# A change to a kernel

A Trainium2 kernel in raw Bass. Each change is traced through the code before it is run; then its result is given, and at the end why.

## The inputs

From the reference program:

~~~python
kernel_name = 'mk_gnn_resnorm_d4_gnn_r32_e7ddc2'
~~~

The reference program's inputs, by name, type and shape:

~~~text
x: float32 [3125, 96]
src: int32 [50000]
dst: int32 [50000]
edge_attr_32: float32 [50000, 32]
edge_weight: float32 [50000]
L1_gnn_W0: float32 [2, 96, 96]
L1_gnn_b0: float32 [2, 96]
L1_gnn_W1: float32 [2, 96, 96]
L1_gnn_b1: float32 [2, 96]
L1_gnn_W2: float32 [2, 192, 96]
L1_gnn_b2: float32 [2, 96]
L3_gnn_W1_msg: float32 [96, 96]
L3_gnn_W1_edge: float32 [32, 96]
L3_gnn_W1_root: float32 [96, 96]
L3_gnn_b1: float32 [96]
L3_gnn_W2_msg: float32 [96, 96]
L3_gnn_W2_edge: float32 [32, 96]
L3_gnn_W2_root: float32 [96, 96]
L3_gnn_b2: float32 [96]
~~~

## The kernel

This version passes the check below. Parts that the changes do not touch are left out, as marked.

~~~python
from contextlib import ExitStack, contextmanager
import concourse.bass as bass
from concourse import mybir
F32 = mybir.dt.float32
F16 = mybir.dt.float16
BF16 = mybir.dt.bfloat16
I32 = mybir.dt.int32
ALU = mybir.AluOpType
ACT = mybir.ActivationFunctionType
AX = mybir.AxisListType
RMAX = bass.bass_isa.ReduceOp.max
P = 128
N, D, E, DE = 3125, 96, 50000, 32
NB = -(-N // P)
NP = NB * P
TURN = 28
# ... lines 17 to 19 left out
NW = -(-N // (2 * W)) * 2
MORE = -(-T // 8) * 8
CHAINS = 2
STEP = MORE // CHAINS
# ... lines 24 to 28 left out
LANES = 4
# ... lines 30 to 33 left out
GROUP = 4
GROUPS = [(a, min(GROUP, NB - a)) for a in range(0, NB, GROUP)]
NG = len(GROUPS)
ENDS = 5
NEND = NB // ENDS
ROOTS_SAGE = 1 + NEND
# ... lines 40 to 52 left out
BY_ACT = (1, 4, 7, 10, 13, 16, 19, 22)
LIMBS = 4
# ... lines 55 to 58 left out
BY_DVE = tuple(b for b in range(NB) if b not in BY_ACT)
SPLIT_B = 13
EPS = 1e-5
# ... lines 62 to 65 left out
    def sem(name):
        used.append(nc.alloc_semaphore(f"{name}_{tag}"))
        return used[-1]
# ... lines 69 to 76 left out
        self.eng, self.sem, self.n = eng, sem, 0
# ... lines 78 to 81 left out
def carver(at):
    flat, at_byte = at.rearrange("p i n -> p (i n)"), [0]
    def take(name, shape, dtype):
# ... lines 85 to 91 left out
        part = flat[0:shape[0], start:start + count * size // 2]
        part = part if dtype == F16 else part.bitcast(dtype)
# ... lines 94 to 97 left out
def blocks_of(ap):
    return ap.rearrange("p (i f) -> p i f", f=D)
def bc_last(ap, n):
    return ap.unsqueeze(2).to_broadcast([ap.shape[0], ap.shape[1], n])
def square_root(nc, act, m, n, x, blk=slice(0, NB)):
    act.wait_ge(m.var_ready, n)
    nc.scalar.activation(m.sd[:, blk], x[:, blk], ACT.Sqrt).then_inc(m.root_done, 1)
def inverse_root(nc, v, do, m, n, x, blk=slice(0, NB)):
    v.wait_ge(m.root_done, n)
    do(nc.vector.reciprocal(m.sd[:, blk], m.sd[:, blk]))
    do(nc.vector.tensor_tensor(m.nt[:, blk], m.sd[:, blk], m.sd[:, blk], ALU.mult))
    do(nc.vector.tensor_tensor(m.nt[:, blk], m.nt[:, blk], x[:, blk], ALU.mult))
    do(nc.vector.tensor_scalar(m.nt[:, blk], m.nt[:, blk], -0.5, 1.5, ALU.mult, ALU.add))
    do(nc.vector.tensor_tensor(x[:, blk], m.sd[:, blk], m.nt[:, blk], ALU.mult))
def centre(nc, do, m, t, sq, blk):
    do(nc.vector.tensor_reduce(m.st1[:, blk], t[:, blk, :], AX.X, ALU.add))
    do(nc.vector.tensor_scalar(m.st1[:, blk], m.st1[:, blk], 1.0 / D, None, ALU.mult))
# ... lines 115 to 124 stand in the diff
    do(nc.vector.tensor_copy(m.kf[:], k[:, 0:1]))
    do(nc.vector.tensor_scalar(m.kf[:], m.kf[:], 40.0, None, ALU.max))
    do(nc.vector.tensor_scalar(m.kg[:], m.kf[:], -1.0, 254.0 + 13.0, ALU.mult, ALU.add))
    do(nc.vector.tensor_copy(k[:, 0:1], m.kg[:]))
    do(nc.vector.tensor_scalar(scale.bitcast(I32), k[:, 0:1], 23, None, ALU.logical_shift_left))
    do(nc.vector.tensor_scalar(m.kg[:], m.kf[:], 13.0, None, ALU.subtract))
    do(nc.vector.tensor_copy(k[:, 0:1], m.kg[:]))
    do(nc.vector.tensor_scalar(unscale.bitcast(I32), k[:, 0:1], 23, None, ALU.logical_shift_left))
def prepare(nc, m, d):
    with stage(nc, "prepare") as (c, sem):
        sb = carver(m.at[:])
# ... lines 136 to 178 left out
        offr, keys, turned = sem("offsets_read"), sem("slot_keys"), sem("keys_turned")
# ... lines 180 to 208 left out
        def _(v):
# ... lines 210 to 235 left out
            for k in range(TN):
                if k >= 2:
                    v.wait_ge(free, k - 1)
                for out, part, n in ((onehi, hi16, HIGH), (onelo, lo16, LOW)):
                    lanes = part[:, k * TURN:(k + 1) * TURN].rearrange("p (g j) -> p g j", j=LANES)
                    shape = [P, TURN // LANES, n, LANES]
# ... lines 242 to 248 left out
            nc.vector.tensor_scalar(m.dinv[:], m.deg[:], 1.0, None, ALU.add).then_inc(m.var_ready, 1)
            inverse_root(nc, v, do, m, 1, m.dinv[:])
            v.sem_inc(degs, 1)
# ... lines 252 to 340 left out
            v.wait_ge(turned, 1)
# ... lines 342 to 344 left out
        def _(a):
            a.wait_ge(iotas, 3)
            nc.scalar.activation(m.row4[:], bc_last(rowi[:, 0:KEYS], LANES), ACT.Copy).then_inc(spread4, 1)
            square_root(nc, a, m, 1, m.dinv[:])
        @b.tensor
        def _(pe):
# ... lines 351 to 376 left out
            mm.then_inc(turned, 1)
def build_counts(nc, m, d):
    with stage(nc, "build") as (c, sem):
        sb = lambda n, s, t: c.enter_context(nc.sbuf_tensor(n, s, t))
        CH, RING, LEAD, PAIRS = 2 * LANES, 3, 2, 8
        FIXED, CHUNKS = NW // CH, SLOTS // CH
# ... lines 383 to 387 left out
        cleared, largest = sem("spare_columns_cleared"), sem("largest_attribute")
        onehot, product = sem("onehot_chunks"), sem("slot_products")
        copied, added = sem("pairs_copied"), [sem("first_chain_added"), sem("second_chain_added")]
# ... lines 391 to 393 left out
        def _(g):
            nc.gpsimd.memset(m.at[:, :, NW * W:NP], 0.0).then_inc(cleared, 1)
            nc.gpsimd.partition_all_reduce(m.eall_max[:], m.emax[:], P, RMAX).then_inc(largest, 1)
            g.wait_ge(largest, 1)
# ... lines 398 to 405 left out
        def _(a):
            for n in range(SLOTS // 2):
                a.wait_ge(product, 2 * n + 2)
                pair = m.ps[:, n % 8, :].rearrange("p (a k) -> p a k", a=2)[:, :, 0:KEYS]
                if n < NW // 2:
                    nc.scalar.activation(m.at[:, :, 2 * W * n:2 * W * (n + 1)].rearrange("p i (a w) -> p i a w", w=W),
                                         pair.rearrange("p a (i w) -> p i a w", w=W), ACT.Copy).then_inc(copied, 1)
                else:
# ... lines 414 to 417 left out
                    nc.scalar.activation(counts[:, q % PAIRS, :, :], pair, ACT.Copy).then_inc(copied, 1)
        @b.vector
        def _(v):
            nc.vector.memset(blank[:], 0.0).then_inc(emptied, 1)
            def lanes_of(table, q):
                if q < FIXED:
                    return table[:, CH * q:CH * (q + 1)].rearrange("p (h j) -> p h j", h=2)
                at = LANES * (q - FIXED)
                return table[:, NW:SLOTS].rearrange("p (h j) -> p h j", h=CHAINS)[:, :, at:at + LANES]
            def onehots(q):
                if q >= RING:
                    v.wait_ge(product, CH * (q - RING + 1))
                for out, table, n in ((onekey, m.keyT, KEYS), (oneplace, m.lowT, P)):
                    lanes = lanes_of(table, q).unsqueeze(2).to_broadcast([P, 2, n, LANES])
                    iota = m.row4[:, 0:n, :].unsqueeze(1).to_broadcast([P, 2, n, LANES])
                    made = nc.vector.tensor_tensor(out[:, q % RING], lanes, iota, ALU.is_equal)
                made.then_inc(onehot, 1)
# ... lines 435 to 440 left out
            for j in range(STEP):
                if j % LANES == 0 and FIXED + LEAD + j // LANES < CHUNKS:
                    onehots(FIXED + LEAD + j // LANES)
                if j % CH == 0:
                    n = min(CH, STEP - j)
                    for x in range(CHAINS):
                        at = NW + x * STEP + j
# ... lines 448 to 474 left out
def count_product(nc, m, parts, blk, bank, before=None):
# ... lines 476 to 481 left out
def appnp(nc, m, d):
    with stage(nc, "l0") as (c, sem):
        sb = lambda n, s, t: c.enter_context(nc.sbuf_tensor(n, s, t))
        parts = m.parts
# ... lines 486 to 489 left out
        gm, ga = sb("gm", [P, 1], F32), sb("ga", [P, 1], F32)
        back = sb("back", [P, NB], F32)
        un, scl = sb("un0", [P, 1], F32), sb("scl0", [P, 1], F32)
        chain, mx, amx, ready = sem("l0_chain"), sem("g_max"), sem("g_max_all"), sem("g_parts")
        prod, taken, high = sem("l0_products"), sem("l0_product_taken"), sem("high_part")
        tmp1 = sem("l0_partial")
        deep, normed, highs = sb("squares", [P, ENDS, D], F32), sem("x_normed"), sem("x_high_parts")
# ... lines 497 to 549 left out
        def _(v):
# ... lines 551 to 588 left out
            def split_row(k, r):
                i, nxt = r % NB, 1 - r // NB
                nc.vector.tensor_copy(parts[:, nxt, i, 0:D], t2[:, r % 2, :]).then_inc(high, 1)
                v.wait_ge(high, 2 * NB * k + (r + 1))
                nc.vector.tensor_tensor(parts[:, nxt, i, D:2 * D], t2[:, r % 2, :], parts[:, nxt, i, 0:D],
                                        ALU.subtract).then_inc(ready, 1)
            def norm_start(g):
                blk = slice(g * ENDS, (g + 1) * ENDS)
                centre(nc, do, m, g0, deep[:], blk)
                nc.vector.tensor_scalar(m.st2[:, blk], m.st2[:, blk], 1.0 / D, EPS, ALU.mult,
                                        ALU.add).then_inc(m.var_ready, 1)
# ... lines 600 to 604 left out
            def low_part(g):
                blk = slice(g * ENDS, (g + 1) * ENDS)
                v.wait_ge(normed, g + 1)
                v.wait_ge(highs, g + 1)
# ... lines 609 to 633 left out
        def _(pe):
            pe.sem_inc(taken, NBK)
            with pe.Fori(0, STEPS // 2) as k:
                for r in range(2 * NB):
                    pe.wait_ge(taken, 2 * NB * k + (r + 1))
                    before = (lambda s: pe.wait_ge(ready, 2 * NB * k + (r + s + 1))) if r % NB == 0 else None
                    count_product(nc, m, parts[:, r // NB], r % NB, r % NBK, before).then_inc(prod, 1)
def sage(nc, m, d):
    with stage(nc, "l1") as (c, sem):
        sb = lambda n, s, t: c.enter_context(nc.sbuf_tensor(n, s, t))
# ... lines 644 to 649 left out
        bias = m.w[:, 0:4 * D].rearrange("p (l s f) -> p l s f", l=2, s=2)
# ... lines 651 to 653 left out
        xT, aggT = sb("sage_xT", [D, 2, GROUP * P], F32), spare("aggT", [D, 2, P], F32)
        gmx, gm, ga = sb("gmx1", [P, NEND], F32), sb("gm1", [P, 1], F32), sb("ga1", [P, 1], F32)
        un, scl = sb("un1", [P, 1], F32), sb("scl1", [P, 1], F32)
        wl, chain, wready = sem("sage_weights"), sem("sage_chain"), sem("weights_ready")
        wturned, wtc, wprod, spread = sem("w_turned"), sem("wT_copied"), sem("w_products"), sem("b_spread")
        turned, xcp = sem("x_turned"), sem("xT_copied")
# ... lines 660 to 662 left out
        mx, amx, scales = sem("y_max"), sem("y_max_all"), sem("scale_known")
        highs, ready = sem("y_high_parts"), sem("y_parts")
# ... lines 665 to 668 left out
        def _(sp):
            for l in range(2):
                sp.dma_start(w[:, l, 0, :], d.W1[l]).then_inc(wl, 16)
                sp.dma_start(w[:, l, 1, :], d.W0[l]).then_inc(wl, 16)
                sp.dma_start(w[:, l, 2, :], d.W2[l, 0:D, :]).then_inc(wl, 16)
                sp.dma_start(w[:, l, 3, :], d.W2[l, D:2 * D, :]).then_inc(wl, 16)
                sp.dma_start(b01[:, l, 0:1], d.b1[l].rearrange("(f a) -> f a", a=1), allow_slow_non_contiguous=True).then_inc(wl, 16)
                sp.dma_start(b01[:, l, 1:2], d.b0[l].rearrange("(f a) -> f a", a=1), allow_slow_non_contiguous=True).then_inc(wl, 16)
                sp.dma_start(b2[:, l, :], d.b2[l:l + 1, :].to_broadcast([P, D])).then_inc(wl, 16)
            sp.wait_ge(wl, 14 * 16)
        @b.gpsimd
        def _(g):
            g.wait_ge(mx, 1)
            nc.gpsimd.partition_all_reduce(ga[:], gm[:], P, RMAX).then_inc(amx, 1)
        @b.scalar
        def _(a):
            for layer in range(2):
                back = 1.0 / XSCALE if layer == 0 else un[:]
                roots = ROOTS_SAGE + layer * NEND
                for i in range(NB + 4):
                    n = layer * NB + i
                    if i < NB and i % GROUP == 0:
                        h = layer * NG + i // GROUP
                        cols = GROUPS[i // GROUP][1] * P
                        a.wait_ge(turned, h + 1)
                        if h >= 2:
                            a.wait_ge(outd, layer * NB + i - GROUP if i >= 2 * GROUP else NB * layer - (GROUP - i) // GROUP)
                        nc.scalar.activation(xT[:, h % 2, 0:cols], m.ps[0:D, 3, 0:cols], ACT.Copy).then_inc(xcp, 1)
                    if i < NB:
# ... lines 698 to 700 left out
                        nc.scalar.activation(agg[:, n % 2, :], m.ps[:, n % 3, 0:D], ACT.Copy, scale=back).then_inc(half, 1)
                    if n == 0:
                        a.wait_ge(wturned, 1)
                        nc.scalar.activation(wT[:], m.ps[0:D, 6, 0:4 * D],
                                             ACT.Copy).then_inc(wtc, 1)
                    if 1 <= i <= NB:
# ... lines 707 to 709 left out
                        nc.scalar.activation(aggT[:, (n - 1) % 2, :], m.ps[0:D, 4 + (n - 1) % 2, 0:P],
                                             ACT.Copy).then_inc(aggtc, 1)
# ... lines 712 to 717 left out
                if layer == 0:
                    a.wait_ge(scales, 1)
                    for g in range(NEND):
                        nc.scalar.activation(m.parts[:, 0, ends(g), 0:D], y[:, ends(g), :], ACT.Copy,
                                             scale=scl[:]).then_inc(highs, 1)
        @b.vector
        def _(v):
            do = Chain(v, chain)
            def spread_biases():
                v.wait_ge(wl, 14 * 16)
# ... lines 728 to 731 left out
            def fold_weights():
# ... lines 733 to 739 left out
                v.sem_inc(wready, 1)
            def deviation(g):
# ... lines 742 to 747 left out
                nc.vector.scalar_tensor_tensor(m.st2[:, blk], m.st2[:, blk], 1.0 / (D - 1), m.padcol[:, blk], ALU.mult,
                                               ALU.add).then_inc(m.var_ready, 1)
            spread_biases()
            for layer in range(2):
                back = 1.0 / XSCALE if layer == 0 else un[:]
                roots = ROOTS_SAGE + layer * NEND
                for i in range(NB + 4):
# ... lines 755 to 761 left out
                    if 3 <= i <= NB + 2 and last_of(i - 3):
# ... lines 763 to 766 left out
                        if layer == 0:
                            v.sem_inc(normed, 1)
                            do(nc.vector.tensor_reduce(gmx[:, g:g + 1], y[:, blk, :].rearrange("p i f -> p (i f)"), AX.X,
                                                       ALU.max, apply_absolute_value=True))
                        else:
                            do(nc.vector.tensor_tensor(y[:, blk, :], y[:, blk, :], m.x[:, blk, :], ALU.add))
                            centre(nc, do, m, y, deep[:], blk)
                            nc.vector.tensor_scalar(m.st2[:, blk], m.st2[:, blk], 1.0 / D, EPS, ALU.mult,
                                                    ALU.add).then_inc(m.var_ready, 1)
# ... lines 776 to 780 left out
                    if 2 <= i <= NB + 1:
# ... lines 782 to 784 left out
                        nc.vector.scalar_tensor_tensor(term[:, q % 2, :], bias[:, layer, 1, :], m.deg[:, i - 2:i - 1],
                                                       bias[:, layer, 0, :], ALU.mult, ALU.add).then_inc(biased, 1)
# ... lines 787 to 793 left out
                if layer == 0:
                    nc.vector.tensor_reduce(gm[:], gmx[:], AX.X, ALU.max).then_inc(mx, 1)
                    v.wait_ge(amx, 1)
                    scale_of(nc, do, m, ga[:], scl[:], un[:])
                    v.sem_inc(scales, 1)
                    for g in range(NEND):
                        v.wait_ge(highs, g + 1)
                        nc.vector.scalar_tensor_tensor(m.parts[:, 0, ends(g), D:2 * D], y[:, ends(g), :], scl[:],
                                                       m.parts[:, 0, ends(g), 0:D], ALU.mult,
                                                       ALU.subtract).then_inc(ready, 1)
        @b.tensor
        def _(pe):
            for layer in range(2):
                src = m.x if layer == 0 else y
                for i in range(NB + 2):
                    n = layer * NB + i
                    if i < NB:
                        if i % GROUP == 0:
# ... lines 812 to 814 left out
                            if h >= 1:
                                pe.wait_ge(xcp, h)
                            for j in range(count):
                                tr = nc.tensor.transpose(m.ps[0:D, 3, j * P:(j + 1) * P], src[:, i + j, :], m.ident[:])
                            tr.then_inc(turned, 1)
# ... lines 820 to 824 left out
                        count_product(nc, m, m.parts[:, 0], i, n % 3, parts_made).then_inc(prod, 1)
                    if n == 0:
                        pe.wait_ge(wl, 14 * 16)
                        for l in range(2):
                            for s in range(2):
                                at = (2 * l + s) * D
                                tr = nc.tensor.transpose(m.ps[0:D, 6, at:at + D], w[:, l, s, :], m.ident[0:D, 0:D])
                        tr.then_inc(wturned, 1)
                    if n == 1:
                        pe.wait_ge(wtc, 1)
                        pe.wait_ge(spread, 4)
                        for l in range(2):
                            for s in range(2):
                                at = (2 * l + s) * D
# ... lines 839 to 851 left out
                    if i >= 2:
                        q, h = n - 2, layer * NG + (i - 2) // GROUP
                        off = (i - 2) % GROUP * P
                        pe.wait_ge(xcp, h + 1)
# ... lines 856 to 862 left out
def weighted_sum(nc, m, d):
    with stage(nc, "l2") as (c, sem):
        sb = lambda n, s, t: c.enter_context(nc.sbuf_tensor(n, s, t))
# ... lines 866 to 871 left out
        sums = sb("sums", [P, NB, D], F32)
# ... lines 873 to 877 left out
        eld, wl = sem("edges_loaded3"), sem("conv_weights")
        srcti, srctf = sb("srcti", [P, T], I32), sb("srctf", [P, T], F32)
        srct = sb("srct", [P, T], F16)
        stl, stm, sts = sem("sources_turned_loaded"), sem("sources_centred"), sem("sources_stored")
        rep, rowd = sem("carry_column"), sem("carry_row")
        chain, xst = sem("l2_chain"), sem("x_stored")
        fetched = [sem(f"weights_loaded_{r}") for r in range(R)]
# ... lines 885 to 890 stand in the diff
            rows = d.mt.rearrange("(k p a) -> p k a", p=P, a=NP)
            sp.dma_start(d.xt.rearrange("(i p) f -> p i f", p=P), m.x[:]).then_inc(xst, 16)
# ... lines 893 to 905 left out
        def _(g):
            g.wait_ge(xst, 16)
# ... lines 908 to 913 stand in the diff
            do = Chain(v, chain)
            v.wait_ge(eld, 16)
# ... lines 916 to 922 left out
            do(nc.vector.tensor_scalar(mcol[:], mcol[:], 1.0, BIG, ALU.subtract, ALU.mult))
            nc.vector.tensor_scalar(mrep[:], m.ones[:, 0:D], mcol[:], None, ALU.mult).then_inc(rep, 1)
            do(nc.vector.tensor_tensor(e_end[:], m.rowptr[:], m.deg[:], ALU.add))
            do(nc.vector.tensor_scalar(e_end[:], e_end[:], 1.0, 0.0, ALU.subtract, ALU.max))
            do(nc.vector.tensor_copy(m.endi[:], e_end[:]))
            def stream_of(out, x):
# ... lines 929 to 934 left out
                do(nc.vector.tensor_tensor(out[:], out[:], rem[:], ALU.subtract))
# ... lines 936 to 941 left out
            do(nc.vector.tensor_scalar(m.some[:], m.deg[:], 0.0, None, ALU.is_gt))
            v.wait_ge(stl, 16)
            do(nc.vector.tensor_copy(srctf[:], srcti[:]))
            nc.vector.tensor_scalar(srct[:], srctf[:], -float(MID), None, ALU.add).then_inc(stm, 1)
# ... lines 946 to 951 stand in the diff
            for a, n in CUTS[1::2]:
                nc.vector.tensor_copy(wide[:, a:a + n], m.ps[0:D, a // CW, 0:n]).then_inc(wided_v, 1)
            for g in range(NB // ENDS):
                blk = slice(g * ENDS, (g + 1) * ENDS)
                v.wait_ge(back, g + 1)
# ... lines 957 to 963 stand in the diff
            for k in range(2):
                a.dma_start(m.wmr[:, k, 0:D], d.Wmsg[k]).then_inc(wl, 16)
                a.dma_start(m.wmr[:, k, D:2 * D], d.Wroot[k]).then_inc(wl, 16)
                for l in range(LIMBS):
                    a.dma_start(m.we[l * DE:(l + 1) * DE, k, :], d.Wedge[k]).then_inc(wl, 16)
                a.dma_start(m.bias[:, k, :], d.bias[k].rearrange("(a f) -> a f", a=1).to_broadcast([P, D])).then_inc(wl, 16)
            a.wait_ge(whole, 1)
# ... lines 971 to 977 stand in the diff
                pe.wait_ge(fetched[k % R], 16 * (k // R) + 16)
                if k == NB:
# ... lines 980 to 988 left out
            pe.sem_inc(whole, 1)
# ... lines 990 to 998 left out
                tr.then_inc(back, 1)
class TableSems:
# ... lines 1001 to 1006 stand in the diff
            a, n = GROUPS[g]
            if ready:
                ready(a + n - 1)
            if g >= 2:
                pe.wait_ge(q.xcp, base + g - 1)
            for j in range(n):
                tr = nc.tensor.transpose(m.ps[0:D, 5 + g % 2, j * P:(j + 1) * P], x[:, a + j, :], m.ident[:])
            tr.then_inc(q.turned, 1)
        if g >= 1:
            p, (a, n) = g - 1, GROUPS[g - 1]
# ... lines 1017 to 1055 stand in the diff
        hotv, hota, gapd = sem("onehots_by_vector"), sem("onehots_by_scalar"), sem("gaps")
        used, closed, picked = sem("onehots_used"), sem("picked_terms_added"), sem("rows_picked")
        flipped, seeded = sem("picked_turned_back"), sem("first_maximum_set")
# ... lines 1059 to 1062 left out
        cgd, res, ost = sem("carries_selected"), sem("result"), sem("out_stored")
# ... lines 1064 to 1066 left out
        by_vector, by_scalar = len(BY_DVE), len(BY_ACT)
        @b.sync
        def _(sp):
# ... lines 1070 to 1072 left out
                sp.dma_start(ea[:, k % 2, :, :], limbs[:, k * TURN:(k + 1) * TURN, :]).then_inc(eal[k % 2], 16)
            def store_run(k, h):
                a, n = STORES[h]
# ... lines 1076 to 1083 stand in the diff
                if k + 2 < TN:
                    sp.wait_ge(terms, NEG * k + NEG)
                    load_ea(k + 2)
                sp.wait_ge(ran, TURN * k + TURN)
                store_run(k, 1)
            for r in rst[0] + rst[1]:
# ... lines 1090 to 1102 stand in the diff
                    for j in range(a, a + n):
                        if j > PICKS or k >= 1:
# ... lines 1105 to 1111 left out
                        nc.gpsimd.indirect_dma_start(msg[:, k % 2, j, :], None, d.yt,
# ... lines 1113 to 1122 left out
        def _(a_):
            sources = d.srct.rearrange("(t e) -> t e", e=P)
            def load_sources(k):
                of = sources[k * TURN:k * TURN + PICKS, :]
                a_.dma_start(srcb[:, k % 2, :, :], of.unsqueeze(0).to_broadcast([P, PICKS, P])).then_inc(srcl[k % 2], 16)
            def onehots(k, blocks):
                for b in blocks:
                    n = BY_ACT.index(b)
                    a_.wait_ge(srcl[k % 2], 16 * (k // 2) + 16)
                    if k >= 1:
                        a_.wait_ge(used, NB * (k - 1) + b + 1)
                    nc.scalar.activation(gap[:], srcb[:, k % 2, :, :].rearrange("p i e -> p (i e)"), ACT.Abs,
                                         bias=m.unshift[:, b:b + 1]).then_inc(gapd, 1)
                    a_.wait_ge(gapd, by_scalar * k + n + 1)
                    nc.scalar.activation(hot[:, b, :], gap[:], ACT.Relu, bias=1.0, scale=-1.0).then_inc(hota, 1)
                    a_.wait_ge(hota, by_scalar * k + n + 1)
            def take_rows(k):
                for h in range(PBANKS):
                    a_.wait_ge(closed, PBANKS * k + h + 1)
                    if k >= 1:
                        a_.wait_ge(flipped, PBANKS * (k - 1) + h + 1)
                    nc.scalar.activation(msgT[:, h, :], m.ps[0:D, PBANKS * (k % 2) + h, :], ACT.Copy).then_inc(picked, 1)
            low = [b for b in BY_ACT if b < SPLIT_B]
            high = [b for b in BY_ACT if b >= SPLIT_B]
# ... lines 1147 to 1156 stand in the diff
            take_rows(0)
            for k in range(TN):
                if k + 1 < TN:
                    onehots(k + 1, high)
                if k + 2 < TN:
                    if k + 3 < TN:
                        a_.wait_ge(hotv, by_vector * (k + 2))
                        load_sources(k + 3)
                    onehots(k + 2, low)
                if k + 1 < TN:
# ... lines 1167 to 1175 stand in the diff
            def onehots(k, blocks):
                for b in blocks:
                    v.wait_ge(srcl[k % 2], 16 * (k // 2) + 16)
                    if k >= 1:
                        v.wait_ge(used, NB * (k - 1) + b + 1)
                    nc.vector.tensor_scalar(hot[:, b, :], srcb[:, k % 2, :, :].rearrange("p i e -> p (i e)"),
# ... lines 1182 to 1210 stand in the diff
            v.wait_ge(seeded, 1)
            def add_terms(k, e):
# ... lines 1213 to 1215 left out
                nc.vector.tensor_tensor(msg[:, k % 2, a:a + n, :], msg[:, k % 2, a:a + n, :],
                                        blocks_of(m.ps[:, 3 * PBANKS + e % EBANKS, 0:n * D]),
                                        ALU.add).then_inc(added, 1)
            for k in range(TN):
                made = [(k + 1, b) for b in high if k + 1 < TN], [(k + 2, b) for b in low if k + 2 < TN]
                made = [x for part in made for x in part]
# ... lines 1222 to 1249 left out
            for g, (a, n) in enumerate(GROUPS):
                v.wait_ge(rd, g + 1)
                nc.vector.tensor_tensor(root[:, a:a + n, :], blocks_of(m.ps[:, 2 + g % 2, 0:n * D]),
                                        bc_mid(m.bias[:, layer, :], n), ALU.add).then_inc(rc, 1)
# ... lines 1254 to 1258 left out
            for g in range(NB // ENDS):
                blk = slice(g * ENDS, (g + 1) * ENDS)
                v.wait_ge(cgd, g + 1)
                do(nc.vector.tensor_tensor(cg[:, blk, :], blocks_of(m.ps[:, g, 0:ENDS * D]),
                                           bc_last(m.nocarry[:, blk], D), ALU.add))
            v.wait_ge(rc, NG)
            copied = 0
            for g in range(NB // ENDS):
                blk = slice(g * ENDS, (g + 1) * ENDS)
                v.wait_ge(rgd[g], 16 * ENDS)
                do(nc.vector.tensor_tensor(rg[:, blk, :], rg[:, blk, :], cg[:, blk, :], ALU.max))
                do(nc.vector.tensor_tensor(rg[:, blk, :], rg[:, blk, :], bc_last(some[:, blk], D), ALU.mult))
                do(nc.vector.tensor_tensor(rg[:, blk, :], rg[:, blk, :], root[:, blk, :], ALU.add))
                do(nc.vector.scalar_tensor_tensor(m.y[:, blk, :], rg[:, blk, :], 0.01, rg[:, blk, :], ALU.mult,
                                                  ALU.max))
# ... lines 1274 to 1296 stand in the diff
                else:
                    pe.wait_ge(hotv, by_vector * k + (BY_DVE.index(b) + 1))
                for part in range(2):
                    for h in range(PBANKS):
                        if b == 0 and part == 0 and not first:
                            pe.wait_ge(picked, PBANKS * k + (h + 1 - 2 * PBANKS))
                        mm = nc.tensor.matmul(m.ps[0:D, PBANKS * odd + h, :], parts[:, b, part * D:(part + 1) * D],
                                              hot[:, b, h * QUAD * P:(h + 1) * QUAD * P], start=(b == 0 and part == 0),
                                              stop=False)
                mm.then_inc(used, 1)
            def close(k, odd, half):
                pe.wait_ge(eal[odd], 16 * half + 16)
                for h in range(PBANKS):
                    tiles = ea[:, odd, h * QUAD:(h + 1) * QUAD, :].rearrange("p t e -> p (t e)")
                    nc.tensor.matmul(m.ps[0:D, PBANKS * odd + h, :], wl[:], tiles, start=False,
# ... lines 1312 to 1321 left out
            def edge_terms(k, odd, half, first, e):
# ... lines 1323 to 1328 left out
                for j in range(n):
                    mm = nc.tensor.matmul(m.ps[:, 3 * PBANKS + e % EBANKS, j * D:(j + 1) * D], ea[:, odd, a + j, :], wl[:],
                                          start=True, stop=True)
                mm.then_inc(terms, 1)
            def turn(k, odd, half, first, more):
                done = 0
                for e in range(NEG):
# ... lines 1336 to 1342 left out
                        done = upto
                    elif e == 0:
# ... lines 1345 to 1351 stand in the diff
            close(0, 0, 0)
            turn(0, 0, 0, True, True)
# ... lines 1354 to 1361 left out
            for g, (a, n) in enumerate(GROUPS):
# ... lines 1363 to 1371 left out
            if layer == 0:
# ... lines 1373 to 1380 left out
                pe.wait_ge(seld, NG)
            pe.wait_ge(rc, NG)
# ... lines 1383 to 1392 left out
def program(nc, x, src_s, dst_s, w_s, src_rows, dst_rows, eaT, src_t, W0, b0, W1, b1, W2, b2,
# ... lines 1394 to 1399 left out
    d.Wmsg, d.Wedge, d.Wroot, d.bias = [Wm1, Wm2], [We1, We2], [Wr1, Wr2], [c1, c2]
    d.off = dram("off", [SG * P], I32)
    d.mt = dram("weight_matrix", [MB * P * NP], F32)
    d.xt, d.yt = dram("x_table", [NP, D], F32), dram("y_table", [NP, D], F32)
    d.eas = dram("edge_limbs", [LIMBS, DE, T, P], F16)
    d.run, d.srct = dram("run_max", [EP, D], F32), dram("sources_by_tile", [EP], F16)
    with ExitStack() as c:
        sb = lambda n, s, t: c.enter_context(nc.sbuf_tensor(n, s, t))
        m = Names()
        m.ps = c.enter_context(nc.psum_tensor("ps", [P, 8, 512], F32))
        m.x = sb("x_sb", [P, NB, D], F32)
        m.row, m.row16, m.col = sb("row", [P, P], F32), sb("row16", [P, 256], F16), sb("col", [P, 1], F32)
# ... lines 1412 to 1416 left out
        m.var_ready, m.root_done = c.enter_context(nc.semaphore("variances")), c.enter_context(nc.semaphore("roots"))
        m.st1, m.st2 = sb("st1", [P, NB], F32), sb("st2", [P, NB], F32)
        m.ki, m.kf, m.kg = sb("ki", [P, 1], I32), sb("kf", [P, 1], F32), sb("kg", [P, 1], F32)
        m.emax, m.eall_max = sb("emax", [P, 1], F32), sb("emax_all", [P, 1], F32)
        m.es, m.unes = sb("ea_scale", [P, 1], F32), sb("ea_unscale", [P, 1], F32)
        m.before, m.carried = sb("before", [P, PARTS], F32), sb("carried", [P, PARTS], I32)
        with ExitStack() as with_at:
            m.at = with_at.enter_context(nc.sbuf_tensor("at", [P, NB, NP], F16))
# ... lines 1425 to 1433 left out
            m.parts = with_at.enter_context(nc.sbuf_tensor("parts", [P, 2, NB, 2 * D], F16))
# ... lines 1435 to 1443 left out
        m.xT, m.ytab = sb("xT_sb", [D, NP], F32), sb("ytab", [P, NB, D], F32)
        m.wmr, m.we = sb("w_msg_root", [D, 2, 2 * D], F32), sb("w_edge", [LIMBS * DE, 2, D], F32)
        m.bias = sb("conv_bias", [P, 2, D], F32)
# ... lines 1447 to 1453 stand in the diff
def kernel(x, src, dst, edge_attr_32, edge_weight, L1_gnn_W0, L1_gnn_b0, L1_gnn_W1, L1_gnn_b1, L1_gnn_W2,
           L1_gnn_b2, L3_gnn_W1_msg, L3_gnn_W1_edge, L3_gnn_W1_root, L3_gnn_b1, L3_gnn_W2_msg,
# ... lines 1456 to 1459 left out
    def padded(a, rows, value=0):
        a = np.asarray(a)
        out = np.full((rows,) + a.shape[1:], value, a.dtype)
        out[:a.shape[0]] = a
        return out
    s, t = padded(src, EP + P, NP - 1), padded(dst, EP + P, NP - 1)
    ea = padded(edge_attr_32, EP).reshape(P, T, DE)
# ... lines 1467 to 1486 left out
~~~

## The check

Each version is built for the chip and then run in the instruction-level simulator with its race detector on. The run must end, and the outputs must be finite and agree with the reference within bounds. A version can fail by a data race, a semaphore race, a deadlock, NaN or inf, wrong values, a read of memory that it has not written, or a refusal by the build. The simulator fills memory that was never written with NaN and refuses most reads of bytes that still belong to an earlier tile.

## Change 1, to the kernel above

~~~diff
--- before.py
+++ after.py
@@ -115,10 +115,12 @@
     do(nc.vector.tensor_tensor(t[:, blk, :], t[:, blk, :], bc_last(m.st1[:, blk], D), ALU.subtract))
     do(nc.vector.tensor_tensor(sq, t[:, blk, :], t[:, blk, :], ALU.mult))
     do(nc.vector.tensor_reduce(m.st2[:, blk], sq, AX.X, ALU.add))
-def scale_by_deviation(nc, v, do, m, out, t, n):
-    nc.vector.tensor_scalar(m.st2[:], m.st2[:], 1.0 / D, EPS, ALU.mult, ALU.add).then_inc(m.var_ready, 1)
-    inverse_root(nc, v, do, m, n, m.st2[:])
-    do(nc.vector.tensor_tensor(out[:], t[:], bc_last(m.st2[:], D), ALU.mult))
+def variance(nc, m, blk):
+    nc.vector.tensor_scalar(m.st2[:, blk], m.st2[:, blk], 1.0 / D, EPS, ALU.mult, ALU.add).then_inc(m.var_ready, 1)
+def normalise(nc, v, do, m, out, t, g, roots):
+    blk = slice(g * ENDS, (g + 1) * ENDS)
+    inverse_root(nc, v, do, m, roots + g + 1, m.st2[:], blk)
+    do(nc.vector.tensor_tensor(out[:, blk, :], t[:, blk, :], bc_last(m.st2[:, blk], D), ALU.mult))
 def scale_of(nc, do, m, big, scale, unscale):
     k = m.ki
     do(nc.vector.tensor_scalar(k[:, 0:1], big.bitcast(I32), 23, None, ALU.logical_shift_right))
@@ -885,6 +887,8 @@
         used, farg = sem("weights_used"), sem("carried_x_gathered")
         whole, wided, wided_v = sem("sums_done"), sem("sums_copied"), sem("sums_copied_v")
         back = sem("sums_turned_back")
+        bound, bounds = sb("bound", [P, 8], F32), sb("bounds", [P, 8], F32)
+        big, widest, widests = sb("largest", [P, 4], F32), sem("weight_maxima"), sem("weight_maxima_all")
         b = c.enter_context(nc.Block())
         @b.sync
         def _(sp):
@@ -908,6 +912,8 @@
             for q in range(PARTS):
                 nc.gpsimd.indirect_dma_start(far[:, q, :], None, d.xt,
                                              bass.IndirectOffsetOnAxis(m.carried[:, q:q + 1], 0)).then_inc(farg, 16)
+            g.wait_ge(widest, 1)
+            nc.gpsimd.partition_all_reduce(bounds[:], bound[:], P, RMAX).then_inc(widests, 1)
             g.wait_ge(farg, 16 * PARTS)
         @b.vector
         def _(v):
@@ -946,6 +952,27 @@
             do(nc.vector.tensor_scalar(m.shift[:], m.row[:, 0:NB], float(P), m.col[:], ALU.mult, ALU.add))
             do(nc.vector.tensor_scalar(m.shift[:], m.shift[:], -float(MID), None, ALU.add))
             do(nc.vector.tensor_scalar(m.unshift[:], m.shift[:], -1.0, None, ALU.mult))
+            v.wait_ge(wl, 144 + 32 * (LIMBS - 1))
+            do(nc.vector.memset(bound[:], 0.0))
+            for at, part in ((0, m.wmr[:, 0, 0:D]), (1, m.wmr[:, 0, D:2 * D]), (2, m.wmr[:, 1, 0:D]), (3, m.we[:, 0, :]),
+                             (4, m.we[:, 1, :]), (5, m.bias[:, 0, :])):
+                do(nc.vector.tensor_reduce(bound[0:part.shape[0], at:at + 1], part, AX.X, ALU.max,
+                                           apply_absolute_value=True))
+            v.sem_inc(widest, 1)
+            v.wait_ge(widests, 1)
+            col = lambda i: bounds[:, i:i + 1]
+            y0, y1, c1, edge = (big[:, i:i + 1] for i in range(4))
+            do(nc.vector.tensor_scalar(y0, col(0), 1.04 * D, None, ALU.mult))
+            do(nc.vector.tensor_scalar(c1, col(1), 1.04 * D, None, ALU.mult))
+            do(nc.vector.tensor_tensor(c1, c1, y0, ALU.add))
+            do(nc.vector.tensor_tensor(c1, c1, col(5), ALU.add))
+            do(nc.vector.tensor_scalar(edge, col(3), m.eall_max[:], 1.04 * DE, ALU.mult, ALU.mult))
+            do(nc.vector.tensor_tensor(c1, c1, edge, ALU.add))
+            do(nc.vector.tensor_scalar(y1, c1, col(2), 1.04 * D, ALU.mult, ALU.mult))
+            for k, y in enumerate((y0, y1)):
+                do(nc.vector.tensor_scalar(edge, col(3 + k), m.unes[:], None, ALU.mult))
+                do(nc.vector.tensor_tensor(y, y, edge, ALU.max))
+                scale_of(nc, do, m, y, m.scl[:, k:k + 1], m.un[:, k:k + 1])
             v.wait_ge(rowd, 1)
             do(nc.vector.tensor_copy(m.mrow[:], m.ps[0:D, 7, 0:P]))
             v.wait_ge(whole, 1)
@@ -957,7 +984,10 @@
                 do(nc.vector.tensor_tensor(sums[:, blk, :], blocks_of(m.ps[:, (g + 7) % 8, 0:ENDS * D]), m.x[:, blk, :],
                                            ALU.add))
                 centre(nc, do, m, sums, sq[:, blk, :], blk)
-            scale_by_deviation(nc, v, do, m, m.x, sums, ROOTS_SAGE + 3 * NEND + 1)
+                variance(nc, m, blk)
+                if g >= 1:
+                    normalise(nc, v, do, m, m.x, sums, g - 1, ROOTS_SAGE + 3 * NEND)
+            normalise(nc, v, do, m, m.x, sums, NEND - 1, ROOTS_SAGE + 3 * NEND)
         @b.scalar
         def _(a):
             a.dma_start(m.srci[:], d.src_s).then_inc(wl, 16)
@@ -971,7 +1001,8 @@
             for q, n in CUTS[0::2]:
                 nc.scalar.activation(wide[:, q:q + n], m.ps[0:D, q // CW, 0:n], ACT.Copy).then_inc(wided, 1)
             a.wait_ge(wl, 144 + 32 * (LIMBS - 1))
-            square_root(nc, a, m, ROOTS_SAGE + 3 * NEND + 1, m.st2[:])
+            for g in range(NEND):
+                square_root(nc, a, m, ROOTS_SAGE + 3 * NEND + g + 1, m.st2[:], slice(g * ENDS, (g + 1) * ENDS))
         @b.tensor
         def _(pe):
             for k in range(MB):
@@ -1001,6 +1032,7 @@
     def __init__(self, sem):
         self.turned, self.xcp = sem("x_turned"), sem("xT_copied")
         self.yd, self.yc = sem("y_product"), sem("y_copied")
+        self.high, self.low = sem("y_high_parts"), sem("y_low_parts")
 def table_products(nc, pe, m, q, x, w, base, ready=None):
     for g in range(NG + 1):
         if g < NG:
@@ -1017,39 +1049,47 @@
             pe.wait_ge(q.xcp, base + p + 1)
             if p >= 2:
                 pe.wait_ge(q.yc, base + p - 1)
+                pe.wait_ge(q.high, base + p - 1)
             for j in range(n):
                 mm = nc.tensor.matmul(m.ps[:, p % 2, j * D:(j + 1) * D], m.xT[:, (a + j) * P:(a + j + 1) * P], w,
                                       start=True, stop=True)
             mm.then_inc(q.yd, 1)
-def table_turned(nc, a_, m, q, base):
-    for g, (a, n) in enumerate(GROUPS):
-        a_.wait_ge(q.turned, base + g + 1)
-        nc.scalar.activation(m.xT[:, a * P:(a + n) * P], m.ps[0:D, 5 + g % 2, 0:n * P], ACT.Copy).then_inc(q.xcp, 1)
-def table_copy(nc, v, m, q, base, g):
+def table_turned(nc, a_, m, q, base, scl):
+    for g in range(NG + 1):
+        if g < NG:
+            a, n = GROUPS[g]
+            a_.wait_ge(q.turned, base + g + 1)
+            nc.scalar.activation(m.xT[:, a * P:(a + n) * P], m.ps[0:D, 5 + g % 2, 0:n * P], ACT.Copy).then_inc(q.xcp, 1)
+        if g >= 1:
+            a, n = GROUPS[g - 1]
+            a_.wait_ge(q.yd, base + g)
+            nc.scalar.activation(m.yparts[:, a:a + n, 0:D], blocks_of(m.ps[:, (g - 1) % 2, 0:n * D]), ACT.Copy,
+                                 scale=scl).then_inc(q.high, 1)
+def table_copy(nc, v, m, q, base, g, scl):
     a, n = GROUPS[g]
     v.wait_ge(q.yd, base + g + 1)
-    nc.vector.tensor_reduce(m.ymax[:, g:g + 1], m.ps[:, g % 2, 0:n * D], AX.X, ALU.max, apply_absolute_value=True)
-    nc.vector.tensor_copy(m.ytab[:, a:a + n, :], blocks_of(m.ps[:, g % 2, 0:n * D])).then_inc(q.yc, 1)
+    nc.vector.tensor_scalar(m.ytab[:, a:a + n, :], blocks_of(m.ps[:, g % 2, 0:n * D]), scl, None,
+                            ALU.mult).then_inc(q.yc, 1)
+    v.wait_ge(q.yc, base + g + 1)
+    v.wait_ge(q.high, base + g + 1)
+    nc.vector.tensor_tensor(m.yparts[:, a:a + n, D:2 * D], m.ytab[:, a:a + n, :], m.yparts[:, a:a + n, 0:D],
+                            ALU.subtract).then_inc(q.low, 1)
 def edge_conv(nc, m, d, layer, out):
     with stage(nc, f"conv_{layer}") as (c, sem):
         sb = lambda n, s, t: c.enter_context(nc.sbuf_tensor(n + f"_c{layer}", s, t))
-        root = sb("scaled_y_then_root", [P, NB, D], F32)
-        scaledy = root
+        root = sb("root", [P, NB, D], F32)
+        parts, scl, un = m.yparts, m.scl[:, layer:layer + 1], m.un[:, layer:layer + 1]
         ea = sb("ea", [LIMBS * DE, 2, TURN, P], F16)
         wl, wrest = sb("w_limbs", [LIMBS * DE, D], F16), sb("w_rest", [LIMBS * DE, D], F32)
         msg, msgT = sb("messages", [P, 2, TURN, D], F32), sb("picked_turned", [D, PBANKS, QUAD * P], F32)
         carT, carr, lastT = sb("carT", [D, P], F32), sb("carr", [P, D], F32), sb("lastT", [D, P], F32)
-        parts = sb("yparts", [P, NB, 2 * D], F16)
         hot = sb("source_onehots", [P, NB, PK], F16)
         after = carver(hot[:])
         rg, cg, qrep = after("rg", [P, NB, D], F32), after("cg", [P, NB, D], F32), after("stream_rep", [P, NB, P], F32)
         srcb, gap = sb("sources_spread", [P, 2, PICKS, P], F16), sb("source_gaps", [P, PK], F16)
-        gm, ga, wm = sb("gmc", [P, 1], F32), sb("gac", [P, 1], F32), sb("wmax", [LIMBS * DE, 1], F32)
-        un, scl = sb("unc", [P, 1], F32), sb("sclc", [P, 1], F32)
         some = sb("some_unscaled", [P, NB], F32)
         q, chain, ydone = TableSems(sem), sem("conv_chain"), sem("ends_done")
-        mx, amx, scales, scaled = sem("y_max"), sem("y_max_all"), sem("scale_known"), sem("y_scaled")
-        highs, split, wscaled = sem("y_high_parts"), sem("y_parts"), sem("edge_weights_scaled")
+        wscaled = sem("edge_weights_scaled")
         yst, eal = sem("y_stored"), [sem("ea_a"), sem("ea_b")]
         got = [[sem(f"rows_{side}_{g}_gathered") for g in range(NEG)] for side in "ab"]
         srcl = [sem("sources_a_loaded"), sem("sources_b_loaded")]
@@ -1076,8 +1116,9 @@
                 sp.dma_start(rdram[:, k * TURN + a:k * TURN + a + n, :], msg[:, k % 2, a:a + n, :]).then_inc(rst[k % 2][h], 16)
             load_ea(0)
             load_ea(1)
-            sp.wait_ge(scaled, 1)
-            sp.dma_start(d.yt.rearrange("(i p) f -> p i f", p=P), scaledy[:]).then_inc(yst, 16)
+            if layer == 0:
+                sp.wait_ge(q.yc, NG)
+            sp.dma_start(d.yt.rearrange("(i p) f -> p i f", p=P), m.ytab[:]).then_inc(yst, 16)
             for k in range(TN):
                 sp.wait_ge(ran, TURN * k + STORES[1][0] + 1)
                 store_run(k, 0)
@@ -1090,13 +1131,13 @@
                 sp.wait_ge(r, 16 * (TN // 2))
             sp.wait_ge(yst, 16)
             if layer == 1:
-                sp.wait_ge(res, 1)
-                sp.dma_start(out.rearrange("(i p) f -> p i f", p=P), m.x[:]).then_inc(ost, 16)
-                sp.wait_ge(ost, 16)
+                for g in range(NEND):
+                    blk = slice(g * ENDS, (g + 1) * ENDS)
+                    sp.wait_ge(res, g + 1)
+                    sp.dma_start(out.rearrange("(i p) f -> p i f", p=P)[:, blk, :], m.x[:, blk, :]).then_inc(ost, 16)
+                sp.wait_ge(ost, 16 * NEND)
         @b.gpsimd
         def _(g):
-            g.wait_ge(mx, 1)
-            nc.gpsimd.partition_all_reduce(ga[:], gm[:], P, RMAX).then_inc(amx, 1)
             g.wait_ge(yst, 16)
             for k in range(TN):
                 for e, (a, n) in enumerate(EGROUPS):
@@ -1147,10 +1188,8 @@
             load_sources(0)
             load_sources(1)
             if layer == 0:
-                table_turned(nc, a_, m, q, 0)
+                table_turned(nc, a_, m, q, 0, scl)
             onehots(0, BY_ACT)
-            a_.wait_ge(scales, 1)
-            nc.scalar.activation(parts[:, :, 0:D], m.ytab[:], ACT.Copy, scale=scl[:]).then_inc(highs, 1)
             a_.wait_ge(hotv, by_vector)
             load_sources(2)
             onehots(1, low)
@@ -1167,9 +1206,10 @@
                     take_rows(k + 1)
             if layer == 0:
                 nc.scalar.activation(qrep[:], bc_last(m.last_stream[:], P), ACT.Copy).then_inc(spread, 1)
-                table_turned(nc, a_, m, q, NG)
+                table_turned(nc, a_, m, q, NG, m.scl[:, 1:2])
             if layer == 1:
-                square_root(nc, a_, m, ROOTS_SAGE + 3 * NEND + 2, m.st2[:])
+                for g in range(NEND):
+                    square_root(nc, a_, m, ROOTS_SAGE + 4 * NEND + g + 1, m.st2[:], slice(g * ENDS, (g + 1) * ENDS))
         @b.vector
         def _(v):
             do = Chain(v, chain)
@@ -1182,29 +1222,16 @@
                                             m.shift[:, b:b + 1], None, ALU.is_equal).then_inc(hotv, 1)
             if layer == 0:
                 for g in range(NG):
-                    table_copy(nc, v, m, q, 0, g)
-                v.wait_ge(q.yc, NG)
-            do(nc.vector.tensor_reduce(gm[:], m.ymax[:], AX.X, ALU.max))
-            do(nc.vector.tensor_reduce(wm[:], m.we[:, layer, :], AX.X, ALU.max, apply_absolute_value=True))
-            do(nc.vector.tensor_scalar(wm[:], wm[:], m.unes[:], None, ALU.mult))
-            nc.vector.tensor_tensor(gm[:], gm[:], wm[:], ALU.max).then_inc(mx, 1)
+                    table_copy(nc, v, m, q, 0, g, scl)
             nc.vector.memset(msg[:, 1, TURN - 1, :], -BIG).then_inc(seeded, 1)
-            onehots(0, BY_DVE[:by_vector // 2])
-            v.wait_ge(amx, 1)
-            scale_of(nc, do, m, ga[:], scl[:], un[:])
-            v.sem_inc(scales, 1)
-            nc.vector.tensor_scalar(scaledy[:], m.ytab[:], scl[:], None, ALU.mult).then_inc(scaled, 1)
-            v.wait_ge(scaled, 1)
-            v.wait_ge(highs, 1)
-            nc.vector.tensor_tensor(parts[:, :, D:2 * D], scaledy[:], parts[:, :, 0:D], ALU.subtract).then_inc(split, 1)
-            onehots(0, BY_DVE[by_vector // 2:])
-            do(nc.vector.tensor_scalar(wrest[:], m.we[:, layer, :], scl[:], m.unes[:], ALU.mult, ALU.mult))
+            onehots(0, BY_DVE)
+            do(nc.vector.tensor_scalar(wrest[:], m.we[:, layer, :], scl, m.unes[:], ALU.mult, ALU.mult))
             do(nc.vector.tensor_copy(wl[:], wrest[:]))
             do(nc.vector.tensor_tensor(wrest[:], wrest[:], wl[:], ALU.subtract))
             for l in LOWROWS:
                 do(nc.vector.tensor_copy(wl[l * DE:(l + 1) * DE, :], wrest[l * DE:(l + 1) * DE, :]))
             v.sem_inc(wscaled, 1)
-            do(nc.vector.tensor_scalar(some[:], m.some[:], un[:], None, ALU.mult))
+            do(nc.vector.tensor_scalar(some[:], m.some[:], un, None, ALU.mult))
             low = [b for b in BY_DVE if b < SPLIT_B]
             high = [b for b in BY_DVE if b >= SPLIT_B]
             onehots(1, low)
@@ -1274,23 +1301,27 @@
                 if layer == 0:
                     v.sem_inc(ydone, 1)
                     while sum(GROUPS[copied]) <= g * ENDS:
-                        table_copy(nc, v, m, q, NG, copied)
+                        table_copy(nc, v, m, q, NG, copied, m.scl[:, 1:2])
                         copied += 1
                 if layer == 1:
                     do(nc.vector.tensor_tensor(m.y[:, blk, :], m.y[:, blk, :], m.x[:, blk, :], ALU.add))
                     centre(nc, do, m, m.y, rg[:, blk, :], blk)
+                    variance(nc, m, blk)
+                    if g >= 1:
+                        normalise(nc, v, do, m, m.x, m.y, g - 1, ROOTS_SAGE + 4 * NEND)
+                        v.sem_inc(res, 1)
             if layer == 0:
                 for g in range(copied, NG):
-                    table_copy(nc, v, m, q, NG, g)
-                v.wait_ge(q.yc, 2 * NG)
+                    table_copy(nc, v, m, q, NG, g, m.scl[:, 1:2])
             if layer == 1:
-                scale_by_deviation(nc, v, do, m, m.x, m.y, ROOTS_SAGE + 3 * NEND + 2)
+                normalise(nc, v, do, m, m.x, m.y, NEND - 1, ROOTS_SAGE + 4 * NEND)
                 v.sem_inc(res, 1)
         @b.tensor
         def _(pe):
             if layer == 0:
                 table_products(nc, pe, m, q, m.x, m.wmr[:, 0, 0:D], 0)
                 pe.wait_ge(q.yc, NG)
+                pe.wait_ge(q.low, NG)
             def pick(k, odd, half, first, b):
                 if b in BY_ACT:
                     pe.wait_ge(hota, by_scalar * k + (BY_ACT.index(b) + 1))
@@ -1345,7 +1376,6 @@
                         turn_back(k, False)
                 if more:
                     close(k + 1, 1 - odd, half + odd)
-            pe.wait_ge(split, 1)
             for b in range(NB):
                 pick(0, 0, 0, True, b)
             pe.wait_ge(wscaled, 1)
@@ -1447,7 +1477,8 @@
         m.last_stream = sb("last_stream", [P, NB], F32)
         m.nocarry, m.some = sb("nocarry", [P, NB], F32), sb("some", [P, NB], F32)
         m.shift, m.unshift = sb("shift", [P, NB], F32), sb("unshift", [P, NB], F32)
-        m.ymax = sb("ymax", [P, NG], F32)
+        m.yparts = sb("yparts", [P, NB, 2 * D], F16)
+        m.scl, m.un = sb("scales", [P, 2], F32), sb("unscales", [P, 2], F32)
         weighted_sum(nc, m, d)
         edge_conv(nc, m, d, 0, out)
         edge_conv(nc, m, d, 1, out)
~~~

### Trace

1. Hunks in order.
 - `scale_by_deviation` becomes `variance` and `normalise`, per group of ENDS blocks (st2, sd, nt, var_ready, root_done).
 - weighted_sum gains `bound`, `bounds`, `big`, and semaphores `widest`, `widests`. GpSimd gets an all-reduce and the vector queue a bound computation into `m.scl`, `m.un`. The norm is pipelined over 5 groups, with five scalar roots.
 - TableSems gains `high`, `low`. table_products waits for `high`. table_turned also reads PSUM banks 0/1 into `m.yparts`. table_copy scales into `m.ytab` and writes low parts.
 - edge_conv drops the max, scale and split machinery. `ytab` is stored straight to `d.yt`, and layer 1 output goes out per group through `res`.
 - `yparts`, `scl`, `un` become kernel-wide; `ymax` goes.

2. Root counts. NB = 25, NEND = 5, ROOTS_SAGE = 6. Before this stage the count is 6 + 15 = 21, as the old `ROOTS_SAGE + 3 * NEND + 1` = 22 confirms. New weighted_sum: scalar waits `var_ready` 22..26. Vector g=0 gives 22; g=1 gives 23, then normalise(0) waits `root_done` 22; g=4 gives 26, then normalise(3) waits 25, and the tail waits 26. conv_1 uses 21 + 5 + g + 1 = 27..31. Conv_0 takes no root. The counts close without a gap.

3. Could normalise(g-1) disturb group g? `sd`, `nt` and `st2` are all sliced by `blk`, so scalar on group g and vector on g-1 touch different columns. `variance` is not chained, but the next vector use of those columns follows `root_done`, which follows `var_ready`. Closed.

4. `m.x` is now written while later groups still read it. Normalise writes blk g-1; the sum of group g reads blk g. The DMA `d.xt <- m.x` was waited by GpSimd (`g.wait_ge(xst, 16)`) before it increments `widests`, and vector waits `widests` first. PE product reads precede `whole` and `back`. Ordered.

5. Does `v.wait_ge(wl, 144 + 32 * (LIMBS - 1))` count right? 144 + 96 = 240. Printed DMAs: srci 1, plus 2 × (1 + 1 + 4 + 1) = 14, total 15 × 16 = 240. It is the full total, so no partial fill can satisfy it.

6. The `bound` columns: memset of all [P,8], then reductions over 96 or 128 partitions with absolute value. Each is chained, so `v.sem_inc(widest, 1)` follows completion. Unwritten NaN cannot reach the all-reduce. GpSimd reads SBUF only. Deadlock? GpSimd waits `xst`, issues gathers, then waits `widest`; vector's visible needs before that are DMA loads. Scalar issues the `wl` loads ahead of `a.wait_ge(whole, 1)`. No cycle in the printed lines.

7. Is the bound valid? A layer-normed row has 1-norm at most D, so |y0| ≤ D·max|W|, with slack 1.04. c1 adds root, bias and DE·eall_max·max|We|; the leaky step does not grow magnitude. y1 ≤ D·c1·max|W|. No fp16 overflow arises if `eall_max` is the absolute maximum, as its semaphore name suggests. The scale may be some 7 bits smaller than before. A scaled value near 2^6 leaves a low part near 2^-5 with fp16's 2^-24 subnormal floor, so high plus low still resolves well. Edge weights near 6e-4 keep roughly 2^-25 absolute error, which is about 1e-6 of a message. Tolerable.

8. `scale_of(..., m.scl[:, k:k+1], ...)` bitcasts a 4-byte column to a 4-byte type. The pointer scalars `scl`, `un` are [P,1] columns, legal for vector and activation. Both columns are written in weighted_sum, before conv_0.

9. Table pipeline, base 0. PE iteration g transposes group g into bank 5 + g%2, then multiplies group g-1 into bank (g-1)%2. At p=2 bank 0 is reused: waits `yc` ≥ 1 and `high` ≥ 1, covering both readers of p=0. At p=6 waits are 5 and 5, covering p=4. Scalar iteration g copies xT g, then waits `yd` g and reads bank (g-1)%2. PE iteration g needs `high` of group g-3, made in scalar iteration g-2. No deadlock. At g=7 scalar takes group 6, one block, and finishes.

10. Are scalar and vector both reading bank g%2 at once? Yes: both wait only on `yd`, and nothing orders the `ACT.Copy` read against the vector `ALU.mult` read. The Trainium skill's PSUM page says two engines on one bank × quadrant collide even read against read. On the chip that is a real hazard. In the check, a data race in the ordinary sense needs a write, and neither read changes PSUM. Whether the simulator counts read against read is not shown. This stays the main risk.

11. Low part: vector waits `yc` g+1 for its own ytab and `high` g+1 for the scalar's parts, then subtracts. The scale is a power of two, so both engines scale exactly alike. PE waits `low` NG before picks, so the removed `split` wait is replaced.

12. Second tables, base 7. Loop g=4 copies groups ending at or before block 20. Group 4 needs `yd` 12, which needs transposes of group 5 (end 24) first; `ydone` = 5 already covers 25 blocks. At g=1, group 0 (end 4) needs group 1's transpose, end 8 ≤ 10. The added `high` wait needs scalar iteration c+1, whose `turned` is equally available. No cycle.

13. Overwrite hazards there. `ytab` is read by the `yst` DMA; GpSimd waits `yst` before its gathers, whose rows feed the running maxima vector must finish. The consuming waits are in lines left out. `yparts` high is overwritten only after `turned` from PE, whose in-order queue has already finished the picks. Closed apart from the unseen waits.

14. Layer 1 has no wait on `low` or `yc`, and the old `v.wait_ge(q.yc, 2 * NG)` is gone. Vector's last write in conv_0 is group 6's low part, with `low` unwaited afterwards. Safety rests on the stage or Block end draining engines; those lines are left out. A stage end that drains the engines orders it; it is a secondary risk.

15. Output: `res` follows a chained normalise, reaching 1..4 in the loop and 5 at the tail; SP stores block group g at `res` ≥ g+1. `ost` is waited at its full 80. SP in layer 0 stores only after `yc` ≥ 7, all blocks written. Removed semaphores have no printed reader left.

16. Space: conv keeps `root` and merely moves `yparts`. weighted_sum carries 9600 more bytes per partition, but its total cannot be formed from printed lines.

17. Forecast: counts, reuse guards and scale bounds all close. The riskiest new access is the scalar read of banks 0/1 beside vector's read. PE reuse is closed by `pe.wait_ge(q.high, base + p - 1)`, leaving only read against read. A pass is more likely; a bank conflict or an unwaited low part would be the first failure.

Verdict before the run: it passes the check (chance of passing: 66 in 100).

### Result

The version failed with a data race.

~~~text
PsumBankConflict: PSUM bank conflict (core 0): Activation READ(ps) and the earlier DVE READ(ps) both use PSUM bank 0, partitions 0-31, and nothing orders them: the earlier instruction is DVE instruction #2965 and engine Activation is only synchronized with DVE instructions through #2964.
Prior Instruction I-17484 : DVE TensorScalarPtr wait:S[y_product_conv_0]>=1 out=[dt.float32@ytab_set:[[2400, 128], [1, 384]]] in=[dt.float32@ps_set:[[4096, 128], [1, 384]], dt.float32@scales_set:[[2, 128], [1, 1]]] op0=AluOpType.mult reverse0=False op1=AluOpType.bypass reverse1=False apply_transpose=False is_tensor_scalar_addr=False is_scalar_tensor_tensor=False is_tensor_tensor_scan=False negate_second_output=False  update:S[y_copied_conv_0]++1
Current Instruction I-16659 : ACT Activation wait:S[y_product_conv_0]>=1 out=[dt.float16@yparts_set:[[4800, 128], [192, 4], [1, 96]]] in=[dt.float32@ps_set:[[4096, 128], [1, 384]], 0, dt.float32@scales_set:[[2, 128], [1, 1]], 0] func=ActivationFunctionType.Copy  update:S[y_high_parts_conv_0]++1
~~~

## Trying a fix

Step 10 found this: I-17484 (DVE) and I-16659 (Activation) both wait only for `y_product_conv_0` >= 1, then read 384 columns of bank 0; Activation is synchronized through DVE #2964, not #2965. Moving the existing `q.high` wait before DVE's read orders both calls of `table_copy`.

~~~diff
--- before.py
+++ after.py
@@ -1069,8 +1069,8 @@
     a, n = GROUPS[g]
     v.wait_ge(q.yd, base + g + 1)
+    v.wait_ge(q.high, base + g + 1)
     nc.vector.tensor_scalar(m.ytab[:, a:a + n, :], blocks_of(m.ps[:, g % 2, 0:n * D]), scl, None,
                             ALU.mult).then_inc(q.yc, 1)
     v.wait_ge(q.yc, base + g + 1)
-    v.wait_ge(q.high, base + g + 1)
     nc.vector.tensor_tensor(m.yparts[:, a:a + n, D:2 * D], m.ytab[:, a:a + n, :], m.yparts[:, a:a + n, 0:D],
                             ALU.subtract).then_inc(q.low, 1)
~~~

Activation now reads each group first and DVE second; PE still waits for `yc` and `high` before it reuses the bank, which orders the next Activation read after DVE's. The same counts are waited for, only earlier, and scalar's `high` needs no vector copy of that group, so no cycle appears. Space is unchanged. The unwaited last `low` of conv_0 and likely ordering in left-out lines remain the risk. Chance of passing: 80 in 100.

The patched version passed the check.

The run confirms that ordering the vector read behind the scalar read cures the conflict; the patched version was not run on a chip. `table_copy` has three printed call sites, not two: one for the first table and two for the second. The moved wait covers all three. What is given up is the overlap of the two reads of one group. `v.wait_ge(q.yd, base + g + 1)` now adds no order, since `high` follows `yd`. The last `low` of conv_0 still has no printed wait; the check found no fault there.

## Why change 1 failed

The deciding rule is that two engines must not use one bank and quadrant unordered, read against read included; it stands in the Trainium skill's PSUM page. Before the change only the vector engine read these two banks in the table pipeline; the scalar engine made the high parts from `m.ytab`. A run on a chip would be harmed when the reads overlap in time: the page reports an error status and wrong data.

The trace in hindsight. Step 10 went wrong. It found the pair and the rule, "nothing orders the `ACT.Copy` read against the vector `ALU.mult` read", then set the finding aside with "a data race in the ordinary sense needs a write". The step itself left open whether the simulator counts read against read, and the page it cited says such reads collide. The forecast should have been a failure.

Step 17 repeats the error by ranking a certain missing order below a pass. Step 9 closes only the reuse by PE: `yc` and `high` order each reader against the next matmul, not against each other.

Step 14's second suspicion, the last low part with no wait at the end of conv_0, also stands in the patched version. That version passed, so the check found no fault there; this says nothing of a chip. The counts in steps 2, 5, 9 and 12 hold on recount. Step 16's 9600 bytes count `yparts` alone: `bound`, `bounds`, `big`, `m.scl` and `m.un` add 96 bytes per partition and `ymax` gives back 28, which has no part in the failure.

To carry over. When a change gives a PSUM bank a second reader on another engine, look for an order between the two reads, direct or through another engine; two reads of one quadrant of the bank that are released by the same matmul count, with nothing else to order them, are a bank conflict even though neither writes.
